# A change to a kernel

A Trainium2 kernel in raw Bass. Each change is traced through the code before it is run; then its result is given, and at the end why.

## The kernel

This version passes the check below. Parts that the changes do not touch are left out, as marked.

~~~python
from contextlib import ExitStack
import concourse.bass as bass
from concourse import mybir
F32 = mybir.dt.float32
F32R = mybir.dt.float32r
F16 = mybir.dt.float16
ALU = mybir.AluOpType
ACT = mybir.ActivationFunctionType
AX = mybir.AxisListType
P = 128
def build(nc, x, w_qk, w_vo, tables, bo, w_base, w_in, b_t, b_base, b_thr, out):
    NT = x.shape[0]
    D = x.shape[2]
    C = D // P
    HEADS = w_qk.shape[0]
    INNER = HEADS * P
    PAIRS = HEADS // 2
    TB = NT // 2
    S = TB * P
# ... lines 20 to 27 left out
    BY_BATCH = [(par, g) for b in range(2) for par in range(2) for g in (2 * b, 2 * b + 1)]
    vo_top_scratch = nc.dram_tensor("vo_top_scratch", [2, P], F32, kind="Internal").ap()
    qk_top_scratch = nc.dram_tensor("qk_top_scratch", [HEADS, P, 2], F32, kind="Internal").ap()
    q_k_scratch = nc.dram_tensor("q_k_scratch", [HEADS, 2, P, 2, S], F32, kind="Internal").ap()
    with ExitStack() as ctx:
        def sb(name, shape, dt=F32, stack=ctx):
            return stack.enter_context(nc.sbuf_tensor(name, shape, dt))
        def sem(name):
            return ctx.enter_context(nc.semaphore(name))
        ps = ctx.enter_context(nc.psum_tensor("ps", [P, 8, 512], F32))
        SCORE, YB, VB, OB = 0, 4, 6, 7
        X_UP, W_UP, QK_UP, P_UP = 2.0 ** 10, 2.0 ** 14, 2.0 ** 9, 2.0 ** 14
        V_DOWN = 2.0 ** 15 / (D * W_UP * X_UP)
        Q_DOWN = 2.0 ** 14 / (D * W_UP * X_UP)
        O_DOWN = 0.5 / P_UP
        B_UP = W_UP * X_UP * V_DOWN * 0.5 / W_UP
        LEAST = 1e-20
        X = (0, 1, 2, 3, 2, 3, 6, 7)
        Z = ((4, 5, 6, 7), (7, 2, 3, 6))
        HIDDEN = (2, 0)
        BASE = ((0, 1, 4, 5), (4, 5, 6, 7))
        HW = (6, 2)
# ... lines 50 to 77 left out
        least_q = sb("least_q", [P, HEADS])
        b_abs = sb("b_abs", [P, 2])
        gain_top = sb("gain_top", [P, 2])
        gain_diag = sb("gain_diag", [P, 2, HEADS])
        gain_down = sb("gain_down", [P, HEADS])
# ... lines 83 to 94 stand in the diff
        tops_v = sb("tops_v", [P, P])
        tops_o = sb("tops_o", [P, P])
# ... lines 97 to 101 left out
        o_down = sb("o_down", [P, 1])
        y_down = sb("y_down", [P, 1])
# ... lines 104 to 111 stand in the diff
            q_s = sb("q_s", [P, 2, TOK], F32, a_only)
            u_stage = sb("u_stage", [P, 2, 2 * D], F32, a_only)
        with ExitStack() as b_only:
            vh = sb("vh", [P, NT, 2 * P], F16, b_only)
# ... lines 116 to 121 left out
        otl = sb("otl", [P, 2, TOK], F16)
        o_t = sb("o_t", [P, 2, S])
        z = sb("z", [P, TB, S])
        hw_hi = sb("hw_hi", [P, 2, S], F32R)
# ... lines 126 to 139 stand in the diff
            return ap.bitcast(F16).rearrange("p (w n) -> p w n", w=2)
        wb_stage = rms_row[:, :, :].rearrange("p w n -> p (w n)").rearrange("p (c n) -> p c n", c=C)
        in_stage = wo_stage[:, :, :].rearrange("p h n -> p (h n)")[:, 0:w_in.shape[1]]
# ... lines 143 to 157 left out
        var_ready = sem("var_ready")
        rstd_ready = sem("rstd_ready")
        x_normed = [sem("x_normed0"), sem("x_normed1")]
        x_turned = sem("x_turned")
        xh_ready = sem("xh_ready")
        xl_ready = sem("xl_ready")
        wa_loaded = [sem(f"wa_loaded{slot}") for slot in range(4)]
        wa_hi_ready = sem("wa_hi_ready")
        wa_lo_ready = sem("wa_lo_ready")
        qk_product = sem("qk_product")
# ... lines 168 to 174 stand in the diff
        rms_row_ready = sem("rms_row_ready")
        y_set = sem("y_set")
# ... lines 177 to 196 left out
        v_top_ready = sem("v_top_ready")
        v_top_stored = sem("v_top_stored")
        v_tops_loaded = sem("v_tops_loaded")
# ... lines 200 to 210 left out
        u_loaded = [sem("u_loaded0"), sem("u_loaded1")]
        u_top_ready = sem("u_top_ready")
        u_begun = sem("u_begun")
        q_s_ready = sem("q_s_ready")
        q_hi_ready = sem("q_hi_ready")
        q_lo_ready = sem("q_lo_ready")
        k_out_ready = sem("k_out_ready")
# ... lines 218 to 226 left out
        q_b_ready = sem("q_b_ready")
# ... lines 228 to 233 stand in the diff
        gain_step = sem("gain_step")
# ... lines 235 to 241 left out
        vl_ready = sem("vl_ready")
# ... lines 243 to 274 left out
        def _(sp):
            def load_wa(h, slot):
                return sp.dma_start(wa_stage[:, slot], w_qk[bass.ds(h, 1)].rearrange(
                    "a p w c n -> p (a w) c n")).then_inc(wa_loaded[slot], 16)
# ... lines 279 to 282 left out
            load_wa(1, 1)
            for t in range(TB, NT):
                sp.dma_start(y[:, t, :], x[t]).then_inc(x_loaded[t], 16)
            load_wa(2, 2)
# ... lines 287 to 293 stand in the diff
                             qk_top[:, par, :]).then_inc(qk_top_stored, 16)
            def load_tops(h, par):
                sp.wait_ge(qk_top_stored, 16 * (h - 1))
                sp.sem_inc(u_begun, 1)
                sp.wait_ge(qk_most_ready, h - 1)
                sp.dma_start(qk_tops[:, par], qk_top_scratch[bass.ds(h, 1)].broadcast_to(
                    [P, P, 2])).then_inc(qk_tops_loaded, 16)
            def load_unit(u, slot, read):
# ... lines 302 to 350 stand in the diff
            sp.wait_ge(o_top_ready, 1)
# ... lines 352 to 359 stand in the diff
            sp.dma_start(tops_o[:, :], vo_top_scratch[1:2].broadcast_to([P, P])).then_inc(o_tops_loaded, 16)
            for s in range(2, 4):
# ... lines 362 to 370 stand in the diff
                    if s == 1:
                        sp.wait_ge(wo_lo_ready, 2 * p + 2)
                        sp.dma_start(wo_stage[:, :, :], w_vo[bass.ds(p + PAIRS + 1, 1)].rearrange(
                            "a p (h n) -> p (a h) n", h=2)).then_inc(wo_loaded, 16)
                    if s == 3 and weights:
                        sp.wait_ge(wv_lo_ready, 2 * p + 4)
                        sp.dma_start(wv_stage[:, :, :], w_vo[bass.ds(p + 2, 1)].rearrange(
                            "a p (c n) -> p (a c) n", c=C)).then_inc(wv_loaded, 16)
                sp.wait_ge(high_ready, 4 * n + 4)
                sp.sem_inc(turn_begun, 1)
                if not (first and s < 2):
                    sp.wait_ge(o_product, n - 1)
                    sp.sem_inc(turn_begun, 1)
# ... lines 384 to 386 left out
                sp.sem_inc(turn_begun, 1)
                sp.dma_start_transpose(pair_k[:, s % 2, 1].rearrange("p i k q -> p (i k) q"),
# ... lines 389 to 398 stand in the diff
            for s in range(4):
                step(PAIRS - 2, s, weights=False)
# ... lines 401 to 405 left out
            sp.dma_start(in_stage, w_in).then_inc(ffn_loaded, 16)
# ... lines 407 to 420 left out
        def _(pool):
# ... lines 422 to 439 left out
            def low_q(par, b, count):
                pool.wait_ge(q_hi_ready, count)
                pool.tensor_tensor(pair(qk_out[:, par, b, 1, :])[:, 1, :], q_s[:, par, b * S:(b + 1) * S],
                                   pair(qk_out[:, par, b, 1, :])[:, 0, :], ALU.subtract).then_inc(q_lo_ready, 1)
            def phase_a(i, first=False):
                for par in range(2):
                    h = 2 * i + par
                    if first:
                        low_q(par, 0, par + 1)
                        low_q(par, 1, par + 3)
                    else:
                        low_q(par, 0, 2 * h + 1)
                        low_q(par, 1, 2 * h + 2)
                    pool.wait_ge(acc_ready, 2 * h + 4)
                    for w in range(2):
                        pool.wait_ge(sq_ready, 5 + 2 * par + w if first else 4 * h + 3 + w)
                        pool.tensor_tensor(acc[:, w, :], acc[:, w, :], squares[:, par, w, :],
                                           ALU.add).then_inc(acc_ready, 1)
# ... lines 458 to 577 left out
            for t in range(TB, NT):
                ln_roots(3, t, 1)
                if t == TB + 2:
                    add_ffn(TB)
# ... lines 582 to 592 stand in the diff
                    act.activation(y[:, t, :], y[:, t, :], ACT.Identity, bias=nmr[:, 0, t:t + 1],
                                   scale=rstd[:, 0, t:t + 1]).then_inc(x_normed[0], 1)
            def high_x(b):
                for t in range(TB * b, TB * b + TB):
                    act.wait_ge(x_turned, t + 1)
                    act.activation(xh[:, :, t * P:(t + 1) * P],
                                   ps[:, X[t], :].rearrange("p (c n) -> p c n", c=C), ACT.Copy,
                                   scale=X_UP).then_inc(xh_ready, 1)
# ... lines 601 to 653 stand in the diff
            def split_wo(pair, slot, h):
                act.activation(wo_hi[:, slot, h, :], wo_stage[:, h, :], ACT.Copy,
                               scale=o_up[:, :]).then_inc(wo_hi_ready, 1)
            with act.Fori(1, PAIRS // 2 - 1) as i:
                for o in range(-2, 2):
                    phase_a(i, o)
            for o in range(-2, 2):
                phase_a(PAIRS // 2 - 1, o)
# ... lines 662 to 681 stand in the diff
                               ACT.Copy, scale=V_DOWN).then_inc(vh_ready, 1)
            def high_k(s, m):
                act.wait_ge(qk_scaled, m + 1)
                act.activation(k_hi[:, s % 2, :], qk_in[:, s, 0, :], ACT.Copy).then_inc(qk_hi_ready, 1)
            def spread(b, bank):
# ... lines 687 to 694 stand in the diff
            act.wait_ge(o_up_ready, 1)
            split_wo(0, 0, 0)
            split_wo(0, 0, 1)
            def evacuate_o(h, s, n):
                act.wait_ge(o_product, n + 1)
                act.sem_inc(o_begun, 1)
                act.activation(o_t[:, s % 2, :], ps[:, OB, :], ACT.Identity, bias=tab[:, 4, bass.ds(h, 1)],
                               scale=O_DOWN).then_inc(o_t_ready, 1)
            def last_output(s, n, bank):
                sl, b = s % 2, s // 2
                act.wait_ge(o_product, n + 1)
                act.activation(ps[:, bank, :], ps[:, bank, :], ACT.Identity,
                               bias=tab[:, 4, HEADS - 2 + sl:HEADS - 1 + sl], scale=O_DOWN).then_inc(o_t_ready, 1)
                act.wait_ge(o_t_ready, n + 1)
                act.activation(oth[:, sl, b * S:(b + 1) * S], ps[:, bank, :], ACT.Copy).then_inc(oth_ready, 1)
            def exponentials(n, sl, i):
                act.wait_ge(max_ready, 4 * n + i + 1)
                act.activation(ps[:, SCORE + i, :], ps[:, SCORE + i, :], ACT.Exp, bias=neg_max[:, sl, i:i + 1],
                               scale=-1.0, accum_out=row_sum[:, sl, i:i + 1]).then_inc(exp_ready, 1)
# ... lines 714 to 735 left out
            def first_steps():
# ... lines 737 to 748 left out
                evacuate_v(3, 4, VB)
                for i in range(TB):
                    exponentials(2, 0, i)
                output(0, 2)
# ... lines 753 to 759 stand in the diff
                def one():
                    act.wait_ge(wo_loaded, 16 * pair + 16)
                    if used is not None:
                        act.sem_inc(o_begun, 1)
# ... lines 764 to 845 left out
        def _(pe):
            def three(outp, lhs, rhs, first, last):
                pe.matmul(outp, lhs[0], rhs[0], start=first, stop=False)
                pe.matmul(outp, lhs[0], rhs[1], start=False, stop=False)
                return pe.matmul(outp, lhs[1], rhs[0], start=False, stop=last)
# ... lines 851 to 864 left out
            def turn_x(b):
                for t in range(TB * b, TB * b + TB):
                    pe.wait_ge(x_normed[t % 2], t // 2 + 1)
# ... lines 868 to 878 stand in the diff
            largest_sums(0)
            pe.wait_ge(xl_ready, TB)
            for pos, (par, g) in enumerate(BY_BATCH):
                if pos < 4:
                    pe.wait_ge(wa_lo_ready, pos + 1)
                if pos == 3:
                    pe.wait_ge(exp_scale_ready, 3)
# ... lines 886 to 904 stand in the diff
                    for c in range(C):
                        ins = three(ps[:, bank, 2 * P * k:2 * P * (k + 1)], (xh[:, c, cols], xl[:, c, cols]),
                                    (wv_hi[:, slot, c], wv_lo[:, slot, c]), c == 0, c == C - 1)
                ins.then_inc(v_product, 1)
            def column_sums(b, bank):
                for w in range(2):
                    for t in range(TB):
                        col = NT * b + TB * w + t
                        tok = slice((TB * b + t) * P, (TB * b + t + 1) * P)
                        ins = pe.matmul(ps[:, bank, col:col + 1], acc[:, w, tok], ones[:, 0:1],
                                        start=True, stop=True)
                ins.then_inc(col_sums, 1)
            def spread(b, bank):
                pe.wait_ge(rms_ready, b + 1)
                for k in range(TB):
                    col = NT * b + TB + k
                    ins = pe.matmul(ps[:, bank, k * P:(k + 1) * P], rms[:, col:col + 1].broadcast_to([P, P]),
                                    ident[:, :], start=True, stop=True)
                ins.then_inc(rms_spread, 1)
# ... lines 924 to 930 stand in the diff
                if pos == 6:
                    spread(0, 4)
# ... lines 933 to 941 stand in the diff
                for h in range(2):
                    ins = three(ps[:, bank, :], (oth[:, h, cols], otl[:, h, cols]),
                                (wo_hi[:, slot, h, :], wo_lo[:, slot, h, :]), h == 0, h == 1)
                ins.then_inc(y_product, 1)
            def scores(n, s, first=False):
                sl = s % 2
                queries = pair(qk_in[:, s, 1, :])
                for i in range(TB):
                    if not first:
                        pe.wait_ge(low_ready, 4 * n - 3 + i)
                    rows = slice(i * P, (i + 1) * P)
# ... lines 953 to 962 left out
            def rows(p, s, par, n, wait=True):
                pair, slot = (p, par) if s == 3 else (p - 1, 1 - par)
# ... lines 965 to 970 left out
            def values(p, s, par, n):
                pair, slot = (p + 1, 1 - par) if s == 3 else (p, par)
                pe.wait_ge(wv_lo_ready, 2 * pair + 2)
                pe.wait_ge(vl_ready, n + 1)
                v_item(slot, 2 * ((s + 1) % 4), VB)
            def step(p, s, par):
                n = 4 * p + s
                pe.wait_ge(qk_lo_ready, n + 1)
                scores(n, s)
                values(p, s, par, n)
                rows(p, s, par, n)
# ... lines 982 to 1002 stand in the diff
                step(1, s, 1)
            with pe.Fori(1, PAIRS // 2 - 1) as i:
# ... lines 1005 to 1093 left out
        def _(dve):
# ... lines 1095 to 1127 left out
            def largest_qk(h, par, slot, count, first=False):
                dve.wait_ge(wa_loaded[slot], count)
                dve.tensor_reduce(qk_top[:, par, :], wa_stage[:, slot].rearrange("p w c n -> p w (c n)"), AX.X,
                                  ALU.max, apply_absolute_value=True).then_inc(qk_top_raw if first else qk_top_ready, 1)
# ... lines 1132 to 1140 left out
            def inverses_up(h, par):
                dve.wait_ge(qk_down_ready, 2 * h + 2)
                dve.reciprocal(qk_up[:, par, :], qk_down[:, par, :]).then_inc(qk_up_ready, 1)
            def query_bias(h, par):
                dve.wait_ge(qk_up_ready, h + 1)
                dve.sem_inc(col_begun, 1)
                dve.tensor_scalar(q_b[:, par:par + 1], tab[:, 0, bass.ds(h, 1)], qk_up[:, par, 0:1], X_UP * Q_DOWN,
                                  ALU.mult, ALU.mult).then_inc(q_b_ready, 1)
            def key_columns(h, par):
                dve.tensor_scalar(k_b[:, par:par + 1], tab[:, 1, bass.ds(h, 1)], qk_up[:, par, 1:2], X_UP,
                                  ALU.mult, ALU.mult).then_inc(k_cols_ready, 1)
                dve.tensor_scalar(k_g[:, par:par + 1], tab[:, 3, bass.ds(h, 1)], qk_down[:, par, 1:2], None,
                                  ALU.mult).then_inc(k_cols_ready, 1)
                dve.tensor_scalar(exp_scale[:, bass.ds(h, 1)], exp_scale[:, bass.ds(h, 1)], qk_down[:, par, 0:1],
                                  None, ALU.mult).then_inc(k_cols_ready, 1)
            def first_factors(h):
                dve.wait_ge(qk_top_summed, h + 1)
                for w in range(2):
                    dve.tensor_scalar(qk_down[:, h, w:w + 1], ps[:, 5, 2 * h + w:2 * h + w + 1], LEAST, 1.0 / W_UP,
# ... lines 1160 to 1183 stand in the diff
                dve.tensor_tensor(tab[:, 3, :], tab[:, 2, :], tab[:, 3, :], ALU.mult).then_inc(gain_step, 1)
            def gain_tops():
                dve.wait_ge(gain_turned, 1)
                dve.tensor_reduce(gain_top[0:HEADS, :], ps[0:HEADS, 6, 0:2 * P].rearrange("p (w n) -> p w n", w=2),
                                  AX.X, ALU.max, apply_absolute_value=True).then_inc(gain_step, 1)
# ... lines 1189 to 1221 left out
            def low_x(tiles):
                for t in tiles:
                    dve.wait_ge(xh_ready, t + 1)
                    cols = slice(t * P, (t + 1) * P)
                    dve.scalar_tensor_tensor(out=xl[:, :, cols],
                                             in0=ps[:, X[t], :].rearrange("p (c n) -> p c n", c=C),
                                             scalar=X_UP, in1=xh[:, :, cols], op0=ALU.mult,
                                             op1=ALU.subtract).then_inc(xl_ready, 1)
# ... lines 1230 to 1240 left out
            offsets(0, 2, 2)
# ... lines 1242 to 1251 stand in the diff
            with_bias(1)
# ... lines 1253 to 1259 stand in the diff
            offsets(0, 4, 2)
# ... lines 1261 to 1263 left out
            largest_qk(2, 0, 2, 16)
            low_x(range(TB, NT))
# ... lines 1266 to 1290 stand in the diff
            def value_factors():
                dve.wait_ge(v_tops_loaded, 16)
                dve.tensor_reduce(most_v[:, :], tops_v[:, :], AX.X, ALU.max).then_inc(v_most_ready, 1)
# ... lines 1294 to 1299 left out
            def value_biases():
                dve.tensor_scalar(tab[:, 4, :], tab[:, 4, :], v_up[:, :], B_UP,
                                  ALU.mult, ALU.mult).then_inc(v_bias_ready, 1)
# ... lines 1303 to 1306 left out
            def out_factors():
                dve.wait_ge(o_tops_loaded, 16)
                dve.tensor_reduce(most_o[:, :], tops_o[:, :], AX.X, ALU.max).then_inc(o_most_ready, 1)
                dve.wait_ge(o_most_ready, 1)
                dve.tensor_scalar(o_down[:, :], most_o[:, :], LEAST, 1.0 / W_UP,
                                  ALU.max, ALU.mult).then_inc(o_down_ready, 1)
                dve.wait_ge(o_down_ready, 1)
# ... lines 1314 to 1346 stand in the diff
                dve.tensor_scalar(sq_eps[:, cols], ps[:, bank, cols], 1.0 / (INNER * X_UP * X_UP), RMS_EPS,
                                  ALU.mult, ALU.add).then_inc(var_ready, 1)
# ... lines 1349 to 1356 left out
            def low_wo(h):
                dve.wait_ge(wo_hi_ready, h + 1)
# ... lines 1359 to 1389 stand in the diff
            def add_y(count, tile, bank):
                dve.wait_ge(y_product, count)
                return dve.scalar_tensor_tensor(out=y[:, tile, :], in0=ps[:, bank, :], scalar=y_down[:, :],
# ... lines 1393 to 1419 left out
                                         op1=ALU.subtract).then_inc(low_ready, 1)
# ... lines 1421 to 1443 stand in the diff
                step(1, s, 1)
            with dve.Fori(1, PAIRS // 2 - 1) as i:
# ... lines 1446 to 1586 left out
def kernel(L0_attn_hidden_states, L0_attn_Wq, L0_attn_bq, L0_attn_Wk, L0_attn_bk, L0_attn_Wv, L0_attn_bv,
# ... lines 1588 to 1593 left out
    D, C = x.shape[-1], x.shape[-1] // P
# ... lines 1595 to 1630 left out
~~~

## The check

Each version is built for the chip and then run in the instruction-level simulator with its race detector on. The run must end, and the outputs must be finite and agree with the reference within bounds. A version can fail by a data race, a semaphore race, a deadlock, NaN or inf, wrong values, a read of memory that it has not written, or a refusal by the build. The simulator fills memory that was never written with NaN and refuses most reads of bytes that still belong to an earlier tile. The race detector takes semaphore waits and drains, with what follows from them, as order. Queue order serves between TensorE's matmuls and transposes, except in the row-tile case below; on another engine it does not order a compute instruction's write after an earlier compute instruction's read, whatever the distance. It also counts as data races, when nothing orders them, two engines on one PSUM bank and 32-partition quadrant, reads included; two matmuls from different row tiles of one tiling mode into one bank and quadrant; and two Pool instructions in which different Q7 cores both read or both write the same 16 partitions, the cores being counted from each operand's start partition. A wait on an engine's compute instruction covers its earlier compute instructions. Most reads of SBUF or PSUM bytes last written under another tensor's name are refused, padding included.

## Change 1, to the kernel above

~~~diff
--- before.py
+++ after.py
@@ -83,12 +83,12 @@
         gain_up = sb("gain_up", [P, HEADS])
         qk_top = sb("qk_top", [P, 2, 2])
         qk_tops = sb("qk_tops", [P, 2, P, 2])
-        qk_most = sb("qk_most", [P, 2, 2])
-        qk_up = sb("qk_up", [P, 2, 2])
-        qk_down = sb("qk_down", [P, 2, 2])
-        q_b = sb("q_b", [P, 2])
-        k_b = sb("k_b", [P, 2])
-        k_g = sb("k_g", [P, 2])
+        qk_most = sb("qk_most", [P, 4, 2])
+        qk_up = sb("qk_up", [P, 4, 2])
+        qk_down = sb("qk_down", [P, 4, 2])
+        q_b = sb("q_b", [P, 4])
+        k_b = sb("k_b", [P, 4])
+        k_g = sb("k_g", [P, 4])
         vo_top = sb("vo_top", [P, 1 + 2 * PAIRS])
         top_v = sb("top_v", [P, 1])
         top_o = sb("top_o", [P, 1])
@@ -104,8 +104,8 @@
         sb("step_to_128", [P, 32])
         with ExitStack() as a_only:
             wa_stage = sb("wa_stage", [P, 4, 2, C, P], F32, a_only)
-            wa_hi = sb("wa_hi", [P, 2, 2, C, P], F16, a_only)
-            wa_lo = sb("wa_lo", [P, 2, 2, C, P], F16, a_only)
+            wa_hi = sb("wa_hi", [P, 4, 2, C, P], F16, a_only)
+            wa_lo = sb("wa_lo", [P, 4, 2, C, P], F16, a_only)
             squares = sb("squares", [P, 2, 2, TOK], F32, a_only)
             acc = sb("acc", [P, 2, TOK], F32, a_only)
             qk_out = sb("qk_out", [P, 2, 2, 2, S], F32, a_only)
@@ -126,14 +126,15 @@
         hw_lo = sb("hw_lo", [P, 2, S], F32R)
         wb_hi = sb("wb_hi", [P, C, D], F32R)[:, :, :]
         wb_lo = sb("wb_lo", [P, C, D], F32R)[:, :, :]
+        in_hi = sb("in_hi", [P, w_in.shape[1]], F32R)[:, :]
+        in_lo = sb("in_lo", [P, w_in.shape[1]], F32R)[:, :]
+        sb("step_to_128_again", [P, 10])
         wo_hi = sb("wo_hi", [P, 2, 2, D], F16)
         wo_lo = sb("wo_lo", [P, 2, 2, D], F16)
         qk_in = sb("qk_in", [P, 4, 2, S])
         k_hi = sb("k_hi", [P, 2, S], F16)
         k_lo = sb("k_lo", [P, 2, S], F16)
         rms_row = sb("rms_row", [P, 2, TOK])
-        in_hi = sb("in_hi", [P, w_in.shape[1]], F32R)[:, :]
-        in_lo = sb("in_lo", [P, w_in.shape[1]], F32R)[:, :]
         def factors(b):
             return rms_row[:, 0, b * S:(b + 1) * S]
         def pair(ap):
@@ -168,7 +169,7 @@
         bias_ready = sem("bias_ready")
         sq_ready = sem("sq_ready")
         acc_ready = sem("acc_ready")
-        stored = [sem("stored0"), sem("stored1")]
+        stored = [[sem(f"stored{par}_{b}") for b in range(2)] for par in range(2)]
         col_sums = sem("col_sums")
         rms_ready = sem("rms_ready")
         rms_spread = sem("rms_spread")
@@ -228,6 +229,7 @@
         k_cols_ready = sem("k_cols_ready")
         col_begun = sem("col_begun")
         b_abs_ready = sem("b_abs_ready")
+        pe_begun = sem("pe_begun")
         exp_begun = sem("exp_begun")
         qk_top_raw = sem("qk_top_raw")
         gain_turned = sem("gain_turned")
@@ -287,7 +289,8 @@
             load_wa(3, 3)
             sp.dma_start(wv_stage[:, :, :].rearrange("p c n -> p (c n)"), w_vo[0]).then_inc(wv_loaded, 16)
             sp.dma_start(wo_stage[:, :, :].rearrange("p h n -> p (h n)"), w_vo[PAIRS]).then_inc(wo_loaded, 16)
-            sp.dma_start(u_stage[:, 0, :], w_vo[0]).then_inc(u_loaded[0], 16)
+            for u in range(2):
+                sp.dma_start(u_stage[:, u, :], w_vo[u]).then_inc(u_loaded[u], 16)
             def store_tops(h, par):
                 sp.wait_ge(qk_top_ready, h + 1)
                 sp.dma_start(qk_top_scratch[bass.ds(h, 1)].rearrange("a p w -> p (a w)"),
@@ -302,49 +305,59 @@
                 sp.wait_ge(u_top_ready, read)
                 sp.dma_start(u_stage[:, slot, :], w_vo[bass.ds(u, 1)].rearrange(
                     "a p n -> p (a n)")).then_inc(u_loaded[slot], 16)
-            def store_qk(h, par, count):
+            def store_qk(h, par, b, count):
                 sp.wait_ge(k_out_ready, count)
                 sp.sem_inc(u_begun, 1)
                 sp.wait_ge(q_lo_ready, count)
-                sp.dma_start(q_k_scratch[bass.ds(h, 1)].rearrange("a b p w n -> p (a b) (w n)"),
-                             qk_out[:, par].rearrange("p b w n -> p b (w n)")).then_inc(stored[par], 16)
-            def phase_a(i, o, last=False):
+                sp.dma_start(q_k_scratch[bass.ds(h, 1), b].rearrange("a p w n -> p (a w) n"),
+                             qk_out[:, par, b]).then_inc(stored[par][b], 16)
+            def phase_a(i, o, weights=True, tops=True, top=True, unit=True):
                 h, par = 4 * i + o, o % 2
-                if not last or o < 0:
-                    sp.wait_ge(wa_lo_ready, 2 * h + 2)
-                    load_wa(h + 4, o % 4)
-                if last:
-                    load_unit(29 + 2 * o, 1, 29 + 2 * o)
-                else:
-                    load_unit(h - 1, 1 - par, h - 1)
-                load_tops(h + 2, par)
-                if not last or o < 1:
-                    store_tops(h + 3, 1 - par)
-                if last and o < 1:
-                    load_unit(30 + 2 * o, 0, 30 + 2 * o)
-                store_qk(h, par, 2 * h + 2)
+                if weights:
+                    sp.wait_ge(wa_lo_ready, 2 * h + 4)
+                    load_wa(h + 5, (o + 1) % 4)
+                if unit:
+                    load_unit(h + 3, 1 - par, h + 3)
+                if tops:
+                    load_tops(h + 3, 1 - par)
+                if top:
+                    store_tops(h + 4, par)
+                store_qk(h, par, 0, 2 * h + 1)
+                store_qk(h, par, 1, 2 * h + 2)
+            sp.wait_ge(wa_lo_ready, 2)
+            load_wa(4, 0)
+            sp.wait_ge(wa_lo_ready, 4)
+            load_wa(5, 1)
             store_tops(2, 0)
             load_tops(2, 0)
-            sp.wait_ge(wa_lo_ready, 2)
-            load_wa(4, 0)
             store_tops(3, 1)
+            load_unit(2, 0, 2)
+            load_unit(3, 1, 3)
             load_tops(3, 1)
-            sp.wait_ge(wa_lo_ready, 4)
-            load_wa(5, 1)
-            store_qk(0, 0, 3)
+            sp.wait_ge(x_turned, NT)
+            for t in range(NT):
+                sp.dma_start(y[:, t, :], bo).then_inc(y_set, 16)
+            store_qk(0, 0, 0, 1)
+            store_qk(1, 1, 0, 2)
+            sp.wait_ge(wa_lo_ready, 6)
+            load_wa(6, 2)
             store_tops(4, 0)
-            store_qk(1, 1, 4)
+            load_tops(4, 0)
+            store_qk(0, 0, 1, 3)
+            store_tops(5, 1)
+            load_unit(4, 0, 4)
+            store_qk(1, 1, 1, 4)
             with sp.Fori(1, PAIRS // 2 - 1) as i:
                 for o in range(-2, 2):
                     phase_a(i, o)
-            for o in range(-2, 2):
-                phase_a(PAIRS // 2 - 1, o, last=True)
-                if o == -2:
-                    sp.wait_ge(v_top_ready, 1)
-                    sp.dma_start(vo_top_scratch[0], top_v[:, :]).then_inc(v_top_stored, 16)
-                if o == -1:
-                    sp.wait_ge(v_top_stored, 16)
-                    sp.dma_start(tops_v[:, :], vo_top_scratch[0:1].broadcast_to([P, P])).then_inc(v_tops_loaded, 16)
+            phase_a(PAIRS // 2 - 1, -2)
+            phase_a(PAIRS // 2 - 1, -1, weights=False)
+            sp.wait_ge(v_top_ready, 1)
+            sp.dma_start(vo_top_scratch[0], top_v[:, :]).then_inc(v_top_stored, 16)
+            phase_a(PAIRS // 2 - 1, 0, weights=False, top=False)
+            sp.wait_ge(v_top_stored, 16)
+            sp.dma_start(tops_v[:, :], vo_top_scratch[0:1].broadcast_to([P, P])).then_inc(v_tops_loaded, 16)
+            phase_a(PAIRS // 2 - 1, 1, weights=False, top=False, tops=False, unit=False)
             def load_qk(pair, s):
                 src = q_k_scratch[bass.ds(2 * pair + s % 2, 1), s // 2:s // 2 + 1]
                 sp.dma_start(qk_in[:, s], src.rearrange("a b p w n -> p (a b w) n")).then_inc(qk_loaded[s], 16)
@@ -352,8 +365,9 @@
             sp.dma_start(vo_top_scratch[1], top_o[:, :]).then_inc(o_top_stored, 16)
             sp.wait_ge(wv_lo_ready, 2)
             sp.dma_start(wv_stage[:, :, :].rearrange("p c n -> p (c n)"), w_vo[1]).then_inc(wv_loaded, 16)
-            sp.wait_ge(stored[0], 16)
-            sp.wait_ge(stored[1], 16)
+            for par in range(2):
+                for b in range(2):
+                    sp.wait_ge(stored[par][b], 16)
             for s in range(2):
                 load_qk(0, s)
             sp.wait_ge(o_top_stored, 16)
@@ -362,9 +376,6 @@
                 load_qk(0, s)
             def step(p, s, first=False, weights=True, more=True):
                 n = 4 * p + s
-                if first:
-                    for t in range(2 * s, 2 * s + 2):
-                        sp.dma_start(y[:, t, :], bo).then_inc(y_set, 16)
                 if more:
                     sp.wait_ge(scores_ready, 4 * n + 4)
                     load_qk(p + 1, s)
@@ -389,10 +400,10 @@
                                        pair_q[:, 1].rearrange("p i k -> p (i k)")).then_inc(low_turned, 16)
             for s in range(4):
                 step(0, s, first=True)
-                if s < 2:
-                    store_qk(HEADS - 2 + s, s, 2 * HEADS - 1 + s)
-            sp.wait_ge(stored[0], 16 * PAIRS)
-            sp.wait_ge(stored[1], 16 * PAIRS)
+                store_qk(HEADS - 2 + s % 2, s % 2, s // 2, 2 * HEADS - 3 + s)
+            for par in range(2):
+                for b in range(2):
+                    sp.wait_ge(stored[par][b], 16 * PAIRS)
             with sp.Fori(1, PAIRS - 2) as p:
                 for s in range(4):
                     step(p, s)
@@ -582,11 +593,11 @@
             add_ffn(TB + 2)
         @block.scalar
         def _(act):
-            def high_wa(h, par, slot):
+            def high_wa(h, slot):
                 act.wait_ge(qk_up_ready, h + 1)
                 for w in range(2):
-                    act.activation(wa_hi[:, par, w], wa_stage[:, slot, w], ACT.Copy,
-                                   scale=qk_up[:, par, w:w + 1]).then_inc(wa_hi_ready, 1)
+                    act.activation(wa_hi[:, slot, w], wa_stage[:, slot, w], ACT.Copy,
+                                   scale=qk_up[:, slot, w:w + 1]).then_inc(wa_hi_ready, 1)
             def norm_x(*tiles):
                 for t in tiles:
                     act.wait_ge(nmr_ready, t // 2 + 1)
@@ -601,53 +612,56 @@
             norm_x(0)
             norm_x(2)
             high_x(0)
-            high_wa(0, 0, 0)
-            high_wa(1, 1, 1)
-            norm_x(4, 6)
+            high_wa(0, 0)
+            high_wa(1, 1)
+            norm_x(4)
+            norm_x(6)
+            high_x(1)
             act.wait_ge(tab_loaded, 16)
             def bias_columns(h, par):
                 act.activation(q_k_bias[:, par, :], tab[:, 0:2, bass.ds(h, 1)].rearrange(
                     "p w a -> p (w a)"), ACT.Copy, scale=X_UP).then_inc(bias_ready, 1)
-            def square(par, g, count):
+            def square(par, g, slot, count):
                 w, b = g % 2, g // 2
                 act.wait_ge(qk_product, count)
                 act.activation(squares[:, par, w, b * S:(b + 1) * S], ps[:, 4 * par + g, :],
                                ACT.Square, bias=q_k_bias[:, par, w:w + 1],
-                               scale=qk_down[:, par, w:w + 1]).then_inc(sq_ready, 1)
-            def query(par, g):
+                               scale=qk_down[:, slot, w:w + 1]).then_inc(sq_ready, 1)
+            def query(par, g, slot):
                 b = g // 2
                 act.activation(q_s[:, par, b * S:(b + 1) * S], ps[:, 4 * par + g, :], ACT.Identity,
-                               bias=q_b[:, par:par + 1], scale=Q_DOWN).then_inc(q_s_ready, 1)
+                               bias=q_b[:, slot:slot + 1], scale=Q_DOWN).then_inc(q_s_ready, 1)
                 act.activation(pair(qk_out[:, par, b, 1, :])[:, 0, :], ps[:, 4 * par + g, :], ACT.Identity,
-                               bias=q_b[:, par:par + 1], scale=Q_DOWN).then_inc(q_hi_ready, 1)
-            def item(par, g, count):
-                square(par, g, count)
+                               bias=q_b[:, slot:slot + 1], scale=Q_DOWN).then_inc(q_hi_ready, 1)
+            def item(par, g, slot, count):
+                square(par, g, slot, count)
                 if g % 2 == 0:
-                    query(par, g)
+                    query(par, g, slot)
             bias_columns(0, 0)
             bias_columns(1, 1)
             act.wait_ge(bias_ready, 2)
             for pos, (par, g) in enumerate(BY_BATCH):
                 if pos == 0 or pos == 2:
                     act.wait_ge(q_b_ready, par + 1)
-                item(par, g, pos + 1)
-                if pos == 2:
-                    high_x(1)
+                item(par, g, par, pos + 1)
+                if pos == 3:
+                    high_wa(2, 2)
                 if pos == 5:
-                    high_wa(2, 0, 2)
+                    high_wa(3, 3)
             def phase_a(i, o):
                 h, par = 4 * i + o, o % 2
-                high_wa(h + 1, 1 - par, (o + 1) % 4)
+                high_wa(h + 2, (o + 2) % 4)
                 bias_columns(h, par)
                 act.wait_ge(bias_ready, h + 1)
                 act.wait_ge(acc_ready, 2 * h + 2)
                 act.sem_inc(exp_begun, 1)
                 act.wait_ge(q_b_ready, h + 1)
-                act.sem_inc(exp_begun, 1)
-                act.wait_ge(stored[par], 16 * (2 * i + o // 2))
-                act.sem_inc(exp_begun, 1)
                 for g in range(4):
-                    item(par, g, 4 * h + g + 1)
+                    if g % 2 == 0:
+                        act.sem_inc(exp_begun, 1)
+                        act.wait_ge(stored[par][g // 2], 16 * (2 * i + o // 2))
+                        act.sem_inc(exp_begun, 1)
+                    item(par, g, o % 4, 4 * h + g + 1)
             def split_wv(pair, slot, c):
                 act.activation(wv_hi[:, slot, c:c + 2, :], wv_stage[:, c:c + 2, :],
                                ACT.Copy, scale=v_up[:, :]).then_inc(wv_hi_ready, 1)
@@ -662,20 +676,21 @@
             act.wait_ge(v_up_ready, 1)
             split_wv(0, 0, 0)
             split_wv(0, 0, 2)
-            high_wa(HEADS - 1, 1, 3)
             for pos, (par, g) in enumerate(BY_BATCH[0:6]):
                 if pos == 0 or pos == 2:
                     act.wait_ge(acc_ready, 2 * HEADS - 2 + pos)
                     act.wait_ge(q_b_ready, HEADS - 1 + par)
-                    act.wait_ge(stored[par], 16 * (PAIRS - 1))
                     bias_columns(HEADS - 2 + par, par)
                     act.wait_ge(bias_ready, HEADS - 1 + par)
-                item(par, g, 8 * (PAIRS - 1) + pos + 1)
+                if pos % 2 == 0:
+                    act.wait_ge(stored[par][g // 2], 16 * (PAIRS - 1))
+                item(par, g, 2 + par, 8 * (PAIRS - 1) + pos + 1)
                 if pos == 3:
                     act.wait_ge(wv_loaded, 32)
                     split_wv(1, 1, 0)
                     split_wv(1, 1, 2)
-            square(*BY_BATCH[6], 8 * PAIRS - 1)
+            act.wait_ge(stored[1][1], 16 * (PAIRS - 1))
+            square(*BY_BATCH[6], 3, 8 * PAIRS - 1)
             def evacuate_v(item, tile, bank):
                 act.wait_ge(v_product, item)
                 act.activation(vh[:, tile:tile + 2, :], ps[:, bank, :].rearrange("p (t n) -> p t n", t=2),
@@ -687,8 +702,8 @@
                 act.wait_ge(rms_spread, b + 1)
                 act.activation(factors(b), ps[:, bank, :], ACT.Copy, scale=QK_UP).then_inc(rms_row_ready, 1)
             spread(0, 4)
-            query(*BY_BATCH[6])
-            square(*BY_BATCH[7], 8 * PAIRS)
+            query(*BY_BATCH[6], 3)
+            square(*BY_BATCH[7], 3, 8 * PAIRS)
             high_k(0, 0)
             evacuate_v(1, 0, VB)
             high_k(1, 1)
@@ -753,7 +768,7 @@
                 high_k(0, 4)
                 for i in range(TB):
                     high_halves(2, 0, i)
-                evacuate_v(4, 6, VB)
+                evacuate_v(4, 6, YB + 1)
                 wo_part(1, 1, 0, None)()
                 step(0, 3, 0, wo_part(1, 1, 1, None))
             def wo_part(pair, slot, h, used):
@@ -868,11 +883,11 @@
                     for c in range(C):
                         ins = pe.transpose(ps[:, X[t], c * P:(c + 1) * P], y[:, t, c * P:(c + 1) * P], ident[:, :])
                     ins.then_inc(x_turned, 1)
-            def q_or_k(par, g):
+            def q_or_k(par, g, slot):
                 w, b = g % 2, g // 2
                 cols = slice(b * S, (b + 1) * S)
                 for c in range(C):
-                    ins = three(ps[:, 4 * par + g, :], (wa_hi[:, par, w, c], wa_lo[:, par, w, c]),
+                    ins = three(ps[:, 4 * par + g, :], (wa_hi[:, slot, w, c], wa_lo[:, slot, w, c]),
                                 (xh[:, c, cols], xl[:, c, cols]), c == 0, c == C - 1)
                 ins.then_inc(qk_product, 1)
             turn_x(0)
@@ -886,19 +901,22 @@
                     turn_x(1)
                 if pos == 4:
                     pe.wait_ge(xl_ready, NT)
-                q_or_k(par, g)
+                q_or_k(par, g, par)
                 if pos == 0:
                     largest_sums(1)
                     turn_tables()
                 if pos == 1:
                     spread_tops()
-            def phase_a(i):
-                for par in range(2):
-                    pe.wait_ge(wa_lo_ready, 4 * i + 2 * par + 2)
-                    for g in range(4):
-                        q_or_k(par, g)
-            with pe.Fori(1, PAIRS - 1) as i:
-                phase_a(i)
+            def phase_a(i, o):
+                h, par = 4 * i + o, o % 2
+                pe.wait_ge(wa_lo_ready, 2 * h + 2)
+                pe.sem_inc(pe_begun, 1)
+                pe.wait_ge(k_out_ready, 2 * h - 2)
+                for g in range(4):
+                    q_or_k(par, g, o % 4)
+            with pe.Fori(1, PAIRS // 2) as i:
+                for o in range(-2, 2):
+                    phase_a(i, o)
             def v_item(slot, tile, bank):
                 for k in range(2):
                     cols = slice((tile + k) * P, (tile + k + 1) * P)
@@ -924,7 +942,8 @@
             for pos, (par, g) in enumerate(BY_BATCH):
                 if pos == 0 or pos == 2:
                     pe.wait_ge(wa_lo_ready, 2 * (HEADS - 1 + par))
-                q_or_k(par, g)
+                    pe.wait_ge(k_out_ready, 2 * (HEADS - 3 + par))
+                q_or_k(par, g, 2 + par)
                 if pos == 4:
                     pe.wait_ge(acc_ready, 2 * HEADS + 4)
                     column_sums(0, 0)
@@ -933,9 +952,7 @@
             pe.wait_ge(q_hi_ready, 2 * HEADS)
             pe.wait_ge(wv_lo_ready, 2)
             v_item(0, 0, VB)
-            pe.wait_ge(acc_ready, 2 * HEADS + 8)
-            pe.wait_ge(k_out_ready, 2 * HEADS)
-            column_sums(1, YB + 1)
+            pe.wait_ge(k_out_ready, 2 * HEADS - 1)
             pe.wait_ge(var_ready, 5)
             def y_item(slot, tile, bank):
                 cols = slice(tile * P, (tile + 1) * P)
@@ -982,21 +999,26 @@
                 attend(n - 1, (s - 1) % 2, (s - 1) % 4 // 2)
             pe.wait_ge(qk_lo_ready, 1)
             scores(0, 0, first=True)
+            pe.wait_ge(acc_ready, 2 * HEADS + 8)
+            pe.wait_ge(k_out_ready, 2 * HEADS)
+            column_sums(1, YB + 1)
             v_item(0, 2, OB)
             spread(1, YB)
             pe.wait_ge(qk_lo_ready, 2)
             scores(1, 1)
             values(0, 1, 0, 1)
+            pe.wait_ge(var_ready, 6)
+            v_item(0, 6, YB + 1)
             pe.wait_ge(qk_lo_ready, 3)
             scores(2, 2)
             attend(0, 0, 0)
-            values(0, 2, 0, 2)
             pe.wait_ge(otl_ready, 1)
             attend(1, 1, 0)
             pe.wait_ge(qk_lo_ready, 4)
             scores(3, 3)
             values(0, 3, 0, 3)
             pe.wait_ge(rms_row_ready, 2)
+            pe.wait_ge(vl_ready, 4)
             rows(0, 3, 0, 3, wait=False)
             attend(2, 0, 1)
             for s in range(4):
@@ -1160,24 +1182,24 @@
                                       ALU.max, ALU.mult).then_inc(qk_down_ready, 1)
                 dve.sem_inc(qk_most_ready, 1)
                 inverses_up(h, h)
-            def next_factors(h, par):
+            def next_factors(h, par, slot):
                 dve.wait_ge(qk_tops_loaded, 16 * (h - 1))
-                dve.tensor_reduce(qk_most[:, par, :], qk_tops[:, par].rearrange("p q w -> p w q"), AX.X,
+                dve.tensor_reduce(qk_most[:, slot, :], qk_tops[:, par].rearrange("p q w -> p w q"), AX.X,
                                   ALU.max).then_inc(qk_most_ready, 1)
                 dve.wait_ge(qk_most_ready, h + 1)
                 dve.sem_inc(col_begun, 1)
-                dve.tensor_scalar(qk_down[:, par, 0:1], qk_most[:, par, 0:1], least_q[:, bass.ds(h, 1)], 1.0 / W_UP,
+                dve.tensor_scalar(qk_down[:, slot, 0:1], qk_most[:, slot, 0:1], least_q[:, bass.ds(h, 1)], 1.0 / W_UP,
                                   ALU.max, ALU.mult).then_inc(qk_down_ready, 1)
-                dve.tensor_scalar(qk_down[:, par, 1:2], qk_most[:, par, 1:2], LEAST, 1.0 / W_UP,
+                dve.tensor_scalar(qk_down[:, slot, 1:2], qk_most[:, slot, 1:2], LEAST, 1.0 / W_UP,
                                   ALU.max, ALU.mult).then_inc(qk_down_ready, 1)
-                inverses_up(h, par)
-                query_bias(h, par)
-                key_columns(h, par)
-            def low_wa(h, par, slot):
+                inverses_up(h, slot)
+                query_bias(h, slot)
+                key_columns(h, slot)
+            def low_wa(h, slot):
                 for w in range(2):
                     dve.wait_ge(wa_hi_ready, 2 * h + w + 1)
-                    dve.scalar_tensor_tensor(out=wa_lo[:, par, w], in0=wa_stage[:, slot, w], scalar=qk_up[:, par, w:w + 1],
-                                             in1=wa_hi[:, par, w], op0=ALU.mult,
+                    dve.scalar_tensor_tensor(out=wa_lo[:, slot, w], in0=wa_stage[:, slot, w],
+                                             scalar=qk_up[:, slot, w:w + 1], in1=wa_hi[:, slot, w], op0=ALU.mult,
                                              op1=ALU.subtract).then_inc(wa_lo_ready, 1)
             def gain_products():
                 dve.wait_ge(tab_loaded, 16)
@@ -1242,10 +1264,10 @@
             normed(3)
             largest_of_first(1)
             with_bias(0)
-            low_x((0,))
+            low_x((0, 1, 2))
             first_factors(0)
-            low_x((1, 2, 3))
-            low_wa(0, 0, 0)
+            low_x((3,))
+            low_wa(0, 0)
             query_bias(0, 0)
             gain_products()
             largest_qk(1, 1, 1, 16, first=True)
@@ -1253,7 +1275,7 @@
             x_moments(4)
             first_factors(1)
             gain_tops()
-            low_wa(1, 1, 1)
+            low_wa(1, 1)
             query_bias(1, 1)
             read_tops()
             x_moments(6)
@@ -1266,25 +1288,32 @@
             scale_tables()
             key_columns(0, 0)
             key_columns(1, 1)
-            def store_k(par, b, h, count):
+            def store_k(par, b, slot, count):
                 dve.wait_ge(sq_ready, count)
                 dve.tensor_scalar(qk_out[:, par, b, 0, :], ps[:, 4 * par + 2 * b + 1, :],
-                                  k_b[:, par:par + 1], k_g[:, par:par + 1],
+                                  k_b[:, slot:slot + 1], k_g[:, slot:slot + 1],
                                   ALU.add, ALU.mult).then_inc(k_out_ready, 1)
-            dve.wait_ge(k_cols_ready, 6)
-            store_k(0, 0, 0, 2)
-            largest_qk(3, 1, 3, 16)
-            store_k(1, 0, 1, 4)
-            store_k(0, 1, 0, 6)
-            next_factors(2, 0)
-            store_k(1, 1, 1, 8)
-            low_wa(2, 0, 2)
-            largest_qk(4, 0, 0, 32)
             def largest_of_unit(u, slot, count):
                 dve.wait_ge(u_loaded[slot], count)
                 dve.sem_inc(col_begun, 1)
                 dve.tensor_reduce(vo_top[:, bass.ds(u + 1, 1)], u_stage[:, slot, :], AX.X, ALU.max,
                                   apply_absolute_value=True).then_inc(u_top_ready, 1)
+            dve.wait_ge(k_cols_ready, 6)
+            store_k(0, 0, 0, 2)
+            largest_of_unit(0, 0, 16)
+            largest_qk(3, 1, 3, 16)
+            largest_of_unit(1, 1, 16)
+            store_k(1, 0, 1, 4)
+            next_factors(2, 0, 2)
+            largest_qk(4, 0, 0, 32)
+            low_wa(2, 2)
+            largest_of_unit(2, 0, 32)
+            store_k(0, 1, 0, 6)
+            next_factors(3, 1, 3)
+            largest_qk(5, 1, 1, 32)
+            low_wa(3, 3)
+            largest_of_unit(3, 1, 32)
+            store_k(1, 1, 1, 8)
             def largest_value():
                 dve.wait_ge(u_top_ready, 1 + PAIRS)
                 dve.tensor_reduce(top_v[:, :], vo_top[:, 0:1 + PAIRS], AX.X, ALU.max).then_inc(v_top_ready, 1)
@@ -1314,33 +1343,30 @@
                 dve.reciprocal(o_up[:, :], o_down[:, :]).then_inc(o_up_ready, 1)
                 dve.tensor_scalar(y_down[:, :], o_down[:, :], v_down[:, :], 1.0 / B_UP,
                                   ALU.mult, ALU.mult).then_inc(y_down_ready, 1)
-            def phase_a(i, o, last=False):
+            def phase_a(i, o, top=True):
                 h, par = 4 * i + o, o % 2
-                if last and o == -2:
-                    largest_value()
-                next_factors(h + 1, 1 - par)
-                if last and o == 0:
-                    value_factors()
-                    value_biases()
-                if not last or o < 1:
-                    largest_qk(h + 3, 1 - par, (o + 3) % 4, 16 * (i + (o + 3) // 4 + 1))
-                low_wa(h + 1, 1 - par, (o + 1) % 4)
-                dve.wait_ge(stored[par], 16 * (2 * i + o // 2))
-                dve.sem_inc(col_begun, 1)
+                next_factors(h + 2, par, (o + 2) % 4)
+                if top:
+                    largest_qk(h + 4, par, o % 4, 16 * (i + (o + 4) // 4 + 1))
+                low_wa(h + 2, (o + 2) % 4)
                 dve.wait_ge(k_cols_ready, 3 * h + 3)
-                if last:
-                    largest_of_unit(28 + 2 * o, 0, 16 * (15 + o))
-                store_k(par, 0, h, 4 * h + 2)
-                if last:
-                    largest_of_unit(29 + 2 * o, 1, 16 * (15 + o))
-                else:
-                    largest_of_unit(h - 2, par, 16 * (2 * i + o // 2))
-                store_k(par, 1, h, 4 * h + 4)
+                for b in range(2):
+                    dve.sem_inc(col_begun, 1)
+                    dve.wait_ge(stored[par][b], 16 * (2 * i + o // 2))
+                    dve.sem_inc(col_begun, 1)
+                    store_k(par, b, o % 4, 4 * h + 2 * b + 2)
+                    if b == 0:
+                        largest_of_unit(h + 2, par, 16 * (2 * i + o // 2 + 2))
             with dve.Fori(1, PAIRS // 2 - 1) as i:
                 for o in range(-2, 2):
                     phase_a(i, o)
-            for o in range(-2, 2):
-                phase_a(PAIRS // 2 - 1, o, last=True)
+            largest_value()
+            phase_a(PAIRS // 2 - 1, -2)
+            phase_a(PAIRS // 2 - 1, -1)
+            phase_a(PAIRS // 2 - 1, 0, top=False)
+            value_factors()
+            value_biases()
+            phase_a(PAIRS // 2 - 1, 1, top=False)
             def mean_squares(b, bank):
                 cols = slice(NT * b, NT * b + NT)
                 dve.wait_ge(col_sums, b + 1)
@@ -1359,31 +1385,30 @@
                 dve.scalar_tensor_tensor(out=wo_lo[:, 0, h, :], in0=wo_stage[:, h, :], scalar=o_up[:, :],
                                          in1=wo_hi[:, 0, h, :], op0=ALU.mult,
                                          op1=ALU.subtract).then_inc(wo_lo_ready, 1)
-            next_factors(HEADS - 1, 1)
             largest_out()
-            low_wa(HEADS - 1, 1, 3)
             low_wv(0, 0)
             low_wv(0, 2)
-            dve.wait_ge(stored[0], 16 * (PAIRS - 1))
+            dve.wait_ge(stored[0][0], 16 * (PAIRS - 1))
             dve.wait_ge(k_cols_ready, 3 * HEADS)
-            store_k(0, 0, HEADS - 2, 8 * PAIRS - 6)
-            dve.wait_ge(stored[1], 16 * (PAIRS - 1))
-            store_k(1, 0, HEADS - 1, 8 * PAIRS - 4)
+            store_k(0, 0, 2, 8 * PAIRS - 6)
+            dve.wait_ge(stored[1][0], 16 * (PAIRS - 1))
+            store_k(1, 0, 3, 8 * PAIRS - 4)
             mean_squares(0, 0)
             low_wv(1, 0)
             low_wv(1, 2)
-            store_k(0, 1, HEADS - 2, 8 * PAIRS - 2)
+            dve.wait_ge(stored[0][1], 16 * (PAIRS - 1))
+            store_k(0, 1, 2, 8 * PAIRS - 2)
             out_factors()
             dve.wait_ge(rms_ready, 1)
             scores_down(0, 0, 0, 0)
-            store_k(1, 1, HEADS - 1, 8 * PAIRS)
+            dve.wait_ge(stored[1][1], 16 * (PAIRS - 1))
+            store_k(1, 1, 3, 8 * PAIRS)
             def split_v(item, tile, bank):
                 dve.wait_ge(vh_ready, item)
                 dve.scalar_tensor_tensor(out=vl[:, tile:tile + 2, :],
                                          in0=ps[:, bank, :].rearrange("p (t n) -> p t n", t=2),
                                          scalar=V_DOWN, in1=vh[:, tile:tile + 2, :], op0=ALU.mult,
                                          op1=ALU.subtract).then_inc(vl_ready, 1)
-            mean_squares(1, YB + 1)
             split_v(1, 0, VB)
             low_wo(0)
             low_wo(1)
@@ -1421,23 +1446,25 @@
             def add_rows(s, n):
                 for k in range(2):
                     add_y(2 * n - 5 + k, 2 * ((s + 1) % 4) + k, YB + k).then_inc(y_added, 1)
-            def step(p, s, par, first=False, value=True, rows=True, down=True):
+            def step(p, s, par, first=False, value=True, rows=True, down=True, bank=VB):
                 n = 4 * p + s
                 sl = s % 2
                 maxima(n, sl)
+                if first:
+                    mean_squares(1, YB + 1)
                 if rows:
                     add_rows((s - 1) % 4, n - 1)
                 inverses(n, sl)
                 for i in range(TB):
                     low_halves(n, sl, i, first)
                 if value:
-                    split_v(n + 2, 2 * ((s + 1) % 4), OB if first else VB)
+                    split_v(n + 2, 2 * ((s + 1) % 4), bank)
                 if down:
                     if first:
                         dve.wait_ge(rms_ready, 2)
                     scores_down(n + 1, 2 * p + (s + 1) % 2 + (2 if s == 3 else 0), 1 - sl, (s + 1) % 4 // 2)
             for s in range(4):
-                step(0, s, 0, first=s == 0, rows=False)
+                step(0, s, 0, first=s == 0, rows=False, bank=(OB, VB, YB + 1, VB)[s])
             dve.wait_ge(y_down_ready, 1)
             dve.wait_ge(y_set, 16 * NT)
             for s in range(4):
~~~

### Trace

1. The diff, in order.
 - Factor tiles `qk_most`, `qk_up`, `qk_down`, `q_b`, `k_b`, `k_g` go from 2 to 4 slots.
 - `wa_hi` and `wa_lo` go from 2 to 4 slots, in `a_only`.
 - `in_hi` and `in_lo` move before `wo_hi`, with a new pad of 40 bytes.
 - `stored` becomes [par][b]; `pe_begun` is new.
 - SP: both `u_stage` slots load early, `store_qk` stores per batch, the `phase_a` order changes, and `y_set` stores move.
 - ACT: `high_wa` takes a slot and runs two heads ahead; `stored` waits are per batch.
 - PE: `q_or_k` takes a slot; the loop runs per head with a `k_out_ready` wait; `column_sums(1, YB + 1)` and `v_item(0, 6, YB + 1)` move.
 - DVE: factors run two heads ahead, `largest_of_unit` is reordered, and `mean_squares(1, YB + 1)` moves.
 - Pool is untouched.

2. Space. `wa_hi` goes from 2·2·4·128·2 = 4096 to 8192 bytes per partition if C is 4 (one bank holds C blocks of 128 columns), and `wa_lo` likewise, so `a_only` grows by 8192. Does a tensor written early now fall under `a_only`? `in_hi` and `in_lo` move ahead of `wo_hi` and push it up by about 8·w_in.shape[1] + 40 bytes. The width is not printed, and lines 116 to 121 are left out, so the overlap cannot be summed. The total grows by little.

3. The slots of `wa_stage`. `load_wa(4, 0)` waits `wa_lo_ready` 2, which `low_wa(0, 0)` raises after ACT's `wa_hi_ready`. `largest_qk(4, 0, 0, 32)` waits for that second load. In the loop, at i = 1, o = -2 (h = 2), SP waits `wa_lo_ready` 8, then loads head 7 in slot 3, which head 3 has left. This agrees.

4. The slots of `wa_hi`. `high_wa(4, 0)` writes slot 0, last read by head 0's matmuls. ACT issues it at h = 2, after it has waited in program order for `qk_product` 8. That count includes all of heads 0 and 1, so the write is ordered.

5. The units. Units 0 and 1 load at 16, units 2 and 3 at 32, unit 4 after `u_top_ready` 4. `load_unit(2, 0, 2)` follows `largest_of_unit` of 0. DVE at h = 2 reads unit 4 with count 16·(2 - 1 + 2) = 48 in slot 0. The third load of that slot makes 48.

6. The per-batch store. `store_qk(h, par, b, count)` waits `k_out_ready` and `q_lo_ready` at one count, then reads all of `qk_out[:, par, b]`: the key, the high query half and the low query half. Do both semaphores count in the same order for heads 0 and 1?
 - `k_out_ready`: the `store_k` calls run (par 0, b 0), (1, 0), (0, 1), (1, 1), as counts 1, 2, 3, 4.
 - `q_hi_ready`: `BY_BATCH` gives the same order, 1 to 4.
 - `q_lo_ready` is raised on Pool. In `phase_a` with `first`, par 0 runs `low_q(par, 0, par + 1)` then `low_q(par, 1, par + 3)`, then the sums into `acc`; only then does par 1 run. The counts are (0, 0) = 1, (0, 1) = 2, (1, 0) = 3, (1, 1) = 4.
 So the orders differ at counts 2 and 3.

7. Running it. `store_qk(0, 0, 0, 1)` waits for 1 and 1 and is sound. `store_qk(1, 1, 0, 2)` waits `k_out_ready` 2, the key of (1, 0), and `q_lo_ready` 2, the low half of (0, 1). The DMA then reads `qk_out[:, 1, 0]`, whose low half Pool writes only at count 3. Before that, Pool waits `acc_ready` 4 and `sq_ready` 5 and 6. Does any earlier SP wait cover it? Apart from the counts of 1 in `store_qk(0, 0, 0, 1)`, the lines before it wait on tops, units, `wa_lo_ready` and `x_turned`, none of which Pool's third `low_q` raises. The read and the write are unordered; the likely schedule reads first, taking bytes never written. The replaced calls used counts 3 and 4 for whole heads, which Pool's order satisfies. The old count 3 covered both batches of head 0; count 2 does not cover head 1.

8. The other early stores. `store_qk(0, 0, 1, 3)` needs `k_out_ready` 3 and `q_lo_ready` 2, and waits for 3 of each. `store_qk(1, 1, 1, 4)` waits for everything. In the loop, head h has counts 2h + 1 and 2h + 2 in both orders. The last heads use 2·HEADS - 3 + s in batch order; Pool's tail is in lines 458 to 577 and cannot be compared.

9. PE's first loop trip: h = 2, par = 0, banks 0 to 3. It waits `wa_lo_ready` 2·2 + 2 = 6 and `k_out_ready` 2·2 - 2 = 2. Head 0's readers of banks 2 and 3 are ACT's square and query at positions 4 and 5, and DVE's `store_k(0, 1, 0, 6)`, which is `k_out_ready` 3. Is that covered by 6? `low_wa(2, 2)` now stands before `store_k(0, 1, 0, 6)` on DVE, and `high_wa(2, 2)` before position 4 on ACT. So neither wait covers the reads. PE's g = 2 and g = 3 matmuls may write banks 2 and 3 while ACT and DVE read them. The Trainium skill's PSUM page says that hardware does not arbitrate two engines in one bank and quadrant but raises an error. Previously `low_wa(2, 0, 2)` followed `store_k(1, 1, 1, 8)`, so the same `wa_lo_ready` count carried the order. At h = 3 the wait is 4, which covers all of heads 0 and 1; at h = 4 it is 6, which covers head 2. Only the first trip is short.

10. The tail. `column_sums(1, YB + 1)` waits `k_out_ready` 2·HEADS, so bank 5 is free of the last keys. `v_item(0, 6, YB + 1)` waits `var_ready` 6, after `mean_squares` reads bank 5. `split_v` takes bank `YB + 1` at s = 2, matching `evacuate_v(4, 6, YB + 1)`. Rows write bank 5 only after the new `vl_ready` 4. These close.

11. Weighing. Two places lack an order. The store of head 1's first batch against Pool's low half is unordered on every schedule, since no chain of waits joins count 2 to the third `low_q`. PE's first loop trip on banks 2 and 3 is equally unordered by its waits, though queue timing may keep it apart. A detector should report the conflict once Pool writes the half. The forecast is a data race, most likely over `qk_out[:, 1, 0]` or on PSUM banks 2 and 3.

Verdict before the run: it fails with a data race (chance of passing: 4 in 100).

### Result

The version failed with a data race.

~~~text
RaceCondition: Single-core race (core 0)
READ(qk_out) without proper synchronization with prior op WRITE(qk_out) which is Pool instruction #21, but this READ is only synchronized with Pool instructions through #18. The current op is SDMA packets on HWDGE queue of SP (qSPDynamicHW) engines 0,1,2,3,4,5,6,7,8,9,10,11,12,13,14,15 (#34 on engine 0).
Prior Instruction I-728 :  PL TensorTensor wait:S[q_hi_ready]>=2 out=[dt.float16@qk_out_set+5632:[[8192, 128], [1, 512]]] in=[dt.float32@q_s_set+1024:[[2048, 128], [1, 512]], dt.float16@qk_out_set+5120:[[8192, 128], [1, 512]]] op=AluOpType.subtract  update:S[q_lo_ready]++1
Current Instruction I-105 :  SP DMACopy wait:S[q_lo_ready]>=2 out=[dt.float32@q_k_scratch_set+262144:[[1024, 128], [1, 1024]]] in=[dt.float32@qk_out_set+2048:[[4096, 128], [1, 1024]]] queue=qSPDynamicHW mode=Copy oob_is_err=True cce_op=AluOpType.bypass single_packet=False ant_dge_precooked=True  update:S[stored1_0]+=16
~~~

## Trying a fix

Step 7 found it: I-105 is `store_qk(1, 1, 0, 2)` with its `q_lo_ready` wait of 2, and Pool #21, I-728, is the third `low_q`. Count 3 covers that write. Step 9's first loop trip on PE is likewise one `k_out_ready` short and is mended too.

~~~diff
--- before.py
+++ after.py
@@ -339,5 +339,5 @@
                 sp.dma_start(y[:, t, :], bo).then_inc(y_set, 16)
             store_qk(0, 0, 0, 1)
-            store_qk(1, 1, 0, 2)
+            store_qk(1, 1, 0, 3)
             sp.wait_ge(wa_lo_ready, 6)
             load_wa(6, 2)
@@ -915,4 +915,5 @@
                 for g in range(4):
                     q_or_k(par, g, o % 4)
+            pe.wait_ge(k_out_ready, 3)
             with pe.Fori(1, PAIRS // 2) as i:
                 for o in range(-2, 2):
~~~

Pool's third `low_q` is head 1's first batch, so count 3 orders the store. `k_out_ready` 3 follows `sq_ready` 6 and head 0's last key, freeing banks 2 and 3 for PE. Neither wait needs a later SP or PE line, so a deadlock is unlikely. The remaining risk is Pool's left-out tail order, the moved tensors and other faults that the early stop hid; a pass is likelier than not. Chance of passing: 74 in 100.

The patched version passed the check.

The run confirms that the reported race is gone and that no other failure shows in the check; the patched version was not run on a chip. Count 3 cures the fault under Pool's order. Since one count serves both waits, the store also waits for head 0's last key, which it does not read; moving `low_q` for (1, 0) to second place in Pool would let count 2 serve. PE's added wait was not tested alone: that it is needed rests on the count in step 9, not on a run.

## Why change 1 failed

The rule, from the check and the Trainium skill's overview, is that engines are ordered only by semaphores, so a count orders a piece only if an increment that it includes comes after that piece, on the piece's own producer or through a chain of waits. Before the change, each count closed a whole head on both producers, and their different batch orders did no harm. A chip could store stale low halves, so it could be harmed too.

The trace in hindsight. Steps 6 and 7 decided it by listing both orders. Step 1 calls the `y_set` transfers stores, but they load `bo` into `y`. Step 7 is false in "the likely schedule reads first": the message gives the write as the prior op. Step 11 errs likewise in "report the conflict once Pool writes the half": the report came at the read. "The total grows by little" in step 2 was a guess; the patched version passed with the same sizes, which settles space in the check, and its pass covers the left-out Pool tail of step 8.

Step 9's second fault recounts correctly: at h = 2 the wait is 2, while `store_k(0, 1, 0, 6)` is count 3. No run reported it. The patched version waits for 3 before the loop, and `store_k`'s wait on `sq_ready` 6 then covers ACT's reads too.

To carry over. When a change splits a store or wait into smaller pieces governed by a shared count on two semaphores, list the order in which each producer raises its count, the unchanged engine included, and check that each number covers the piece on both: the patched count 3 is a different piece's increment on each semaphore, and yet it covers both parts of the store.
